# Extra TensorE filler matmuls in the first two groups of the FFN phase

A Trainium2 kernel in raw Bass for eight cores, reviewed for correctness before it was run.

## The reference

~~~python
import numpy as np
import jax
import jax.numpy as jnp
def _softmax(x, axis=-1):
    return jax.nn.softmax(x, axis=axis)
def _gelu(x):
    return jax.nn.gelu(x, approximate=True)
def _silu(x):
    return jax.nn.silu(x)
def _sigmoid(x):
    return jax.nn.sigmoid(x)
def _layernorm(x, axis=-1, eps=1e-5):
    m = jnp.mean(x, axis=axis, keepdims=True)
    v = jnp.var(x, axis=axis, keepdims=True)
    return (x - m) / jnp.sqrt(v + eps)
def _scatter_add(tgt, idx, src, axis=0):
    return tgt.at[idx].add(src)
def _segment_sum(src, seg, n):
    return jax.ops.segment_sum(src, seg, n)
kernel_name = 'mk_seq_preln_d1_jaxref_1024_4d04ab'
def setup_inputs(seed: int = 0):
    np.random.seed(seed)
    _w = jnp.asarray
    def _L0_attn_setup():
        import jax, jax.numpy as jnp
        import numpy as np
        B, S, D = (2, 2048, 1024)
        H = 16
        DH = D // H
        key = jax.random.key(seed)
        k1, k2, k3, k4 = jax.random.split(key, 4)
        scale = 0.02
        x = jax.random.normal(k1, (B, S, D), dtype=jnp.float32)
        W_query = jax.random.normal(k2, (D, D), dtype=jnp.float32) * scale
        W_key = jax.random.normal(k3, (D, D), dtype=jnp.float32) * scale
        W_value = jax.random.normal(k4, (D, D), dtype=jnp.float32) * scale
        return {'x': x, 'W_query': W_query, 'W_key': W_key, 'W_value': W_value}
    _L0_attn_in = _L0_attn_setup()
    def _L0_ffn_setup():
        import jax, jax.numpy as jnp
        import numpy as np
        B, S, D_MODEL, D_HIDDEN = (4, 2048, 1024, 4096)
        def act_quant(x):
            scale = 127.0 / jnp.clip(jnp.max(jnp.abs(x), axis=-1, keepdims=True), 1e-05)
            return jnp.clip(jnp.round(x * scale), -128, 127) / scale
        def weight_quant(w):
            scale = 1.0 / jnp.clip(jnp.mean(jnp.abs(w)), 1e-05)
            return jnp.clip(jnp.round(w * scale), -1, 1) / scale
        def bit_linear(x, w):
            xq = x + jax.lax.stop_gradient(act_quant(x) - x)
            wq = w + jax.lax.stop_gradient(weight_quant(w) - w)
            return jnp.einsum('bsd,hd->bsh', xq, wq)
        def depthwise_conv1d(x_bcl, w, b):
            y = jax.lax.conv_general_dilated(x_bcl, w, window_strides=(1,), padding=[(1, 1)], dimension_numbers=('NCH', 'OIH', 'NCH'), feature_group_count=x_bcl.shape[1])
            return y + b[None, :, None]
        key = jax.random.key(seed)
        ks = jax.random.split(key, 5)
        lim1 = 1.0 / np.sqrt(D_MODEL)
        lim2 = 1.0 / np.sqrt(D_HIDDEN)
        limc = 1.0 / np.sqrt(3.0)
        return {'x': jax.random.normal(ks[0], (B, S, D_MODEL), dtype=jnp.float32), 'w1': jax.random.uniform(ks[1], (D_HIDDEN, D_MODEL), jnp.float32, -lim1, lim1), 'conv_w': jax.random.uniform(ks[2], (D_HIDDEN, 1, 3), jnp.float32, -limc, limc), 'conv_b': jax.random.uniform(ks[3], (D_HIDDEN,), jnp.float32, -limc, limc), 'w2': jax.random.uniform(ks[4], (D_MODEL, D_HIDDEN), jnp.float32, -lim2, lim2)}
    _L0_ffn_in = _L0_ffn_setup()
    _d = {
        "L0_attn_x": _L0_attn_in["x"],
        "L0_attn_W_query": _L0_attn_in["W_query"],
        "L0_attn_W_key": _L0_attn_in["W_key"],
        "L0_attn_W_value": _L0_attn_in["W_value"],
        "L0_ffn_w1": _L0_ffn_in["w1"],
        "L0_ffn_conv_w": _L0_ffn_in["conv_w"],
        "L0_ffn_conv_b": _L0_ffn_in["conv_b"],
        "L0_ffn_w2": _L0_ffn_in["w2"],
    }
    _x0 = _d["L0_attn_x"]
    _d["L0_attn_x"] = jax.random.normal(jax.random.fold_in(jax.random.key(seed), 1), (8, 2048, 1024), dtype=_x0.dtype)
    del _x0
    return _d
def reference(L0_attn_x, L0_attn_W_query, L0_attn_W_key, L0_attn_W_value, L0_ffn_w1, L0_ffn_conv_w, L0_ffn_conv_b, L0_ffn_w2):
    def _L0_attn_ref(x, W_query, W_key, W_value):
        import jax, jax.numpy as jnp
        import numpy as np
        B, S, D = (2, 2048, 1024)
        H = 16
        DH = D // H
        b, n, d_in = x.shape
        q = (x @ W_query).reshape(b, n, H, DH).transpose(0, 2, 1, 3)
        k = (x @ W_key).reshape(b, n, H, DH).transpose(0, 2, 1, 3)
        v = (x @ W_value).reshape(b, n, H, DH).transpose(0, 2, 1, 3)
        scores = jnp.einsum('bhqd,bhkd->bhqk', q, k)
        causal = jnp.tril(jnp.ones((n, n), dtype=bool))
        scores = jnp.where(causal, scores, -jnp.inf)
        weights = jax.nn.softmax(scores / jnp.sqrt(jnp.float32(DH)), axis=-1)
        ctx = jnp.einsum('bhqk,bhkd->bhqd', weights, v)
        return ctx.transpose(0, 2, 1, 3).reshape(b, n, H * DH)
    def _L0_ffn_ref(x, w1, conv_w, conv_b, w2):
        import jax, jax.numpy as jnp
        import numpy as np
        B, S, D_MODEL, D_HIDDEN = (4, 2048, 1024, 4096)
        def act_quant(x):
            scale = 127.0 / jnp.clip(jnp.max(jnp.abs(x), axis=-1, keepdims=True), 1e-05)
            return jnp.clip(jnp.round(x * scale), -128, 127) / scale
        def weight_quant(w):
            scale = 1.0 / jnp.clip(jnp.mean(jnp.abs(w)), 1e-05)
            return jnp.clip(jnp.round(w * scale), -1, 1) / scale
        def bit_linear(x, w):
            xq = x + jax.lax.stop_gradient(act_quant(x) - x)
            wq = w + jax.lax.stop_gradient(weight_quant(w) - w)
            return jnp.einsum('bsd,hd->bsh', xq, wq)
        def depthwise_conv1d(x_bcl, w, b):
            y = jax.lax.conv_general_dilated(x_bcl, w, window_strides=(1,), padding=[(1, 1)], dimension_numbers=('NCH', 'OIH', 'NCH'), feature_group_count=x_bcl.shape[1])
            return y + b[None, :, None]
        h = bit_linear(x, w1)
        h = depthwise_conv1d(h.transpose(0, 2, 1), conv_w, conv_b)
        h = h.transpose(0, 2, 1)
        h = jax.nn.silu(h)
        return bit_linear(h, w2)
    x = L0_attn_x
    x = x + _L0_attn_ref(_layernorm(x, axis=-1), L0_attn_W_query, L0_attn_W_key, L0_attn_W_value)
    x = x + _L0_ffn_ref(_layernorm(x, axis=-1), L0_ffn_w1, L0_ffn_conv_w, L0_ffn_conv_b, L0_ffn_w2)
    return x
~~~

## The kernel before

This version passed the check below.

Parts that the change does not touch are left out, as marked.

~~~python
from contextlib import ExitStack
import numpy as np
import concourse.bass as bass
import concourse.mybir as mybir
from concourse.bass_utils import run_bass_kernel_spmd
F32 = mybir.dt.float32
BF16 = mybir.dt.bfloat16
F16 = mybir.dt.float16
F8 = mybir.dt.float8e4
AF = mybir.ActivationFunctionType
ALU = mybir.AluOpType
AX = mybir.AxisListType
S = 2048
D = 1024
H = 16
DH = 64
HID = 4096
NCORES = 8
NT = S // 128
GRP = 256
NGRP = S // GRP
VW = DH + 1
QD = 4 * GRP
HR = 12
NP = 8
UN = 40
NU = NP * UN
RP = 8
FIRST = (0, 4, 12, 24)
PM = 3
# ... lines 31 to 40 left out
def build_program():
    nc = bass.Bass("TRN2", target_bir_lowering=False)
    x_h = nc.dram_tensor("x", [S, D], F32, kind="ExternalInput").ap()
    wqk_h = nc.dram_tensor("wqk", [NP, 2, 128, D], F32, kind="ExternalInput").ap()
    wv_h = nc.dram_tensor("wv", [D, D], F32, kind="ExternalInput").ap()
    w1q_h = nc.dram_tensor("w1q", [8, 128, HID], F32, kind="ExternalInput").ap()
    w2p_h = nc.dram_tensor("w2p", [128, 32 * D], F32, kind="ExternalInput").ap()
    convw_h = nc.dram_tensor("convw", [128, 96], F32, kind="ExternalInput").ap()
    convb_h = nc.dram_tensor("convb", [128, 32], F32, kind="ExternalInput").ap()
    idbf_h = nc.dram_tensor("idbf", [128, 128], BF16, kind="ExternalInput").ap()
    idf_h = nc.dram_tensor("idf", [128, 128], F32, kind="ExternalInput").ap()
    mask_h = nc.dram_tensor("mask", [128, 128], BF16, kind="ExternalInput").ap()
    negm_h = nc.dram_tensor("negm", [128, 128], BF16, kind="ExternalInput").ap()
    onesb_h = nc.dram_tensor("onesb", [128, 1], BF16, kind="ExternalInput").ap()
    onesf_h = nc.dram_tensor("onesf", [128, 1], F32, kind="ExternalInput").ap()
    onesrow_h = nc.dram_tensor("onesrow", [1, 128], F32, kind="ExternalInput").ap()
    out_h = nc.dram_tensor("out", [S, D], F32, kind="ExternalOutput").ap()
    x1scr = nc.dram_tensor("x1scr", [S, D], F32, kind="Internal").ap()
    t1scr = nc.dram_tensor("t1scr", [8, 128, HID], F8, kind="Internal").ap()
    t2scr = nc.dram_tensor("t2scr", [128, 32 * D], F8, kind="Internal").ap()
    es = ExitStack()
    with es:
        def sem(name):
            return es.enter_context(nc.semaphore(name))
        def sb(name, shape, dt, at=es):
            return at.enter_context(nc.sbuf_tensor(name, shape, dt))
        def ps(name, shape, dt, at=es):
            return at.enter_context(nc.psum_tensor(name, shape, dt))
# ... lines 69 to 137 left out
        a_own = sem("a_own")
        idbf = sb("idbf_s", [128, 128], BF16)
        idf = sb("idf_s", [128, 128], F32)
        maskt = sb("mask_s", [128, 128], BF16)
# ... lines 142 to 182 left out
        PT = sb("PT", [128, RP * 1024], BF16, esA2)
# ... lines 184 to 191 left out
        hqb = sb("hqb", [128, 32 * GRP], F16, esB)
        xqT = sb("xqT", [128, 8 * (S + 2)], BF16, esB)
        w1b = sb("w1b", [128, 3 * 8 * 512], F8, esB)
        xqf = sb("xqf", [128, 2 * D], F16, esB)
# ... lines 196 to 209 left out
        psM = [ps(f"psM{i}", [128, 512], F32, esB) for i in range(4)]
        psO = [ps(f"psO{i}", [128, 512], F32, esB) for i in range(2)]
        esB.close()
        block = es.enter_context(nc.Block())
        BEFORE = {7: 0, 9: 1, 12: 2, 13: 3, 14: 4, 15: 5}
        STEPS = []
# ... lines 216 to 218 left out
        NSTEP = 64
        MAGIC = 12582912.0
# ... lines 221 to 255 left out
        SCALED = {2: (0, 1), 3: (2,), 4: (3, 4), 5: (5,), 6: (6,), 7: (7,)}
        ROUNDED = {3: (0, 1), 4: (2,), 5: (3, 4), 6: (5,), 7: (6,)}
# ... lines 258 to 268 left out
        def _(e):
# ... lines 270 to 278 left out
            def load_w(k):
# ... lines 280 to 286 left out
                e.dma_start(out=wbuf_slot(k), in_=src).then_inc(d_wb[k % 2], 16)
            e.dma_start(out=idbf[:], in_=idbf_h[:]).then_inc(d_id, 16)
            load_x(0)
            load_wv(0)
# ... lines 291 to 387 left out
        def _(e):
# ... lines 389 to 450 left out
            def place_guards():
                e.wait_ge(t_qk, 8 * NP)
                ap = xqT[:].rearrange("p (c s) -> p c s", s=S + 2)
                e.memset(ap[:, :, 0:1], 0.0)
                e.memset(ap[:, :, S + 1:S + 2], 0.0).then_inc(g_guard, 1)
# ... lines 456 to 546 left out
        def _(e):
            def turn_ln(st):
# ... lines 549 to 551 left out
                for c in range(8):
                    at = (st % 2) * D + 128 * c
                    inst = e.transpose(psTr[st % 2][:, 128 * c:128 * (c + 1)],
                                       lnst[:, at:at + 128], idbf[:])
                inst.then_inc(t_lntr, 1)
            def values(st):
# ... lines 558 to 573 left out
                            start=(kc == 0), stop=(kc == 7))
                    inst.then_inc(t_v, 1)
            def project(c, w, half, bank):
                hp = c // 4
                if half == 0:
                    e.wait_ge(g_wqk, 2 * hp + w + 1)
                    if w == 0 and c >= 1:
                        e.wait_ge(v_q, c)
                    if w == 0 and c >= 4:
                        e.wait_ge(a_k, c)
                    if w == 1 and c >= 4:
                        e.wait_ge(v_q, c + 1)
                    if w == 1 and c >= 1:
                        e.wait_ge(a_k, c)
                for kc in range(4 * half, 4 * half + 4):
                    at = ((hp % 2) * 2 + w) * D + 128 * kc
                    x0 = S * kc + 512 * (c % 4)
                    inst = e.matmul(bank[:], wqkb[:, at:at + 128],
                                    ln1T[:, x0:x0 + 512],
                                    start=(kc == 0), stop=(kc == 7))
                if half == 1:
                    inst.then_inc(t_qk, 1)
            def norms(d):
                e.wait_ge(g_sq, 4 * (d + 1))
                if d >= 1:
                    e.wait_ge(a_c, d)
                if d in (6, 10):
                    e.wait_ge(v_fin, 3 if d == 6 else 6)
                for k in range(16):
                    inst = e.matmul(psN[:, k:k + 1],
                                    sqb[:, 128 * k:128 * (k + 1)],
                                    onesb[:, 0:1], start=True, stop=True,
                                    skip_group_check=True)
                inst.then_inc(t_nrm, 1)
            def turn_norms(d):
                e.wait_ge(v_nmx, d + 1)
                for k in range(4):
                    inst = e.transpose(psN[0:1, 128 * k:128 * (k + 1)],
                                       nmx[:, k:k + 1], idf[:])
                inst.then_inc(t_nrt, 1)
            def spread_bound(d):
                e.wait_ge(v_prod, d + 1)
                e.matmul(psN[:, 300:302], onesrow[0:1, :], nrm[0:1, 4:6],
                         start=True, stop=True).then_inc(t_cb, 1)
            def weight_sum(f):
                e.wait_ge(v_fin, 3 * f + 1)
                e.wait_ge(a_c, 6 if f == 0 else 10)
                e.matmul(psN[0:1, 308:309], onesf[:, 0:1], smalls[:, 30:31],
                         start=True, stop=True).then_inc(t_fin, 1)
            def spread_scale_w(f):
                e.wait_ge(v_fin, 3 * f + 2)
                e.matmul(psN[:, 309:310], onesrow[0:1, :], nrm[0:1, 9:10],
                         start=True, stop=True)
                e.matmul(psN[:, 310:311], onesrow[0:1, :], nrm[0:1, 8:9],
                         start=True, stop=True).then_inc(t_fin, 1)
            def scores(u):
                hp, t, kc = unit_of(u)
                j = max(0, kc - 4 * t)
                qk = (qkE, qkO)[hp % 2]
                k0 = S + 128 * kc
                q0 = 512 * t + 128 * j
                n = 512 - 128 * j
                if u >= 2:
                    e.wait_ge(a_exp, u - 1)
                bP = psS[u % 2]
                masked = hp >= PM and kc >= 4 * t
                for h in range(2):
                    inst = e.matmul(bP[:, 512 * h + 128 * j:512 * (h + 1)],
                                    qk[64 * h:64 * (h + 1), k0:k0 + 128],
                                    qk[64 * h:64 * (h + 1), q0:q0 + n],
                                    start=True, stop=not masked,
                                    tile_position=(64 * h, 0),
                                    skip_group_check=True)
                if masked:
                    for h in range(2):
                        at = 512 * h + 128 * j
                        inst = e.matmul(bP[:, at:at + 128], idbf[:], negm[:],
                                        start=False, stop=True,
                                        skip_group_check=True)
                inst.then_inc(t_sc, 1)
            def context(u):
                hp, t, kc = unit_of(u)
                j = max(0, kc - 4 * t)
                if kc == 0 and 4 * hp + t >= 1:
                    e.wait_ge(v_epi, 4 * hp + t)
                if kc >= 4 * t and hp < PM:
                    e.wait_ge(g_mask, 4 * (4 * hp + t) + j + 1)
                else:
                    e.wait_ge(a_exp, u + 1)
                for h in range(2):
                    v0 = (kc * H + 2 * hp + h) * VW
                    for m in range(j, 4):
                        p0 = 512 * h + 128 * m
                        inst = e.matmul(
                            psPV[:, 512 * h + VW * m:512 * h + VW * (m + 1)],
                            pt_unit(u)[:, p0:p0 + 128], vaug[:, v0:v0 + VW],
                            start=(kc == 0 and m == 0),
                            stop=(kc == 4 * t + 3 and m == 3),
                            skip_group_check=True)
                inst.then_inc(t_pv, 1)
            def filler(s):
                if s == 0:
                    e.wait_ge(v_q, 4 * NP)
                    e.wait_ge(a_k, 4 * NP)
                if s == 9:
                    e.wait_ge(a_c, 2 * NP)
                e.matmul((psQK, psN)[s >= 9][:], idbf[:], vaug[:, 0:512],
                         start=True, stop=True, skip_group_check=True)
            def transpose_xq(st):
                e.wait_ge(g_xqs, st + 1)
                if st == 0:
                    e.wait_ge(v_q, 4 * NP)
                    e.wait_ge(a_k, 4 * NP)
                if st >= 1:
                    e.wait_ge(a_xqT, st)
                for c in range(8):
                    at = (st % 2) * D + 128 * c
                    inst = e.transpose(psTb[:, 128 * c:128 * (c + 1)],
                                       xqs[:, at:at + 128], idbf[:])
                inst.then_inc(t_xqtr, 1)
            e.wait_ge(d_id, 16)
            turn_ln(0)
            turn_ln(1)
            for st in range(NT):
                values(st)
                if st + 2 < NT:
                    turn_ln(st + 2)
                if st % 4 == 3:
                    c = st // 4
                    e.wait_ge(v_lnT, st + 1)
                    project(c, 0, 0, psQK)
                    project(c, 0, 1, psQK)
                    project(c, 1, 0, psK)
                    project(c, 1, 1, psK)
                if st == 5:
                    e.wait_ge(d_const, 96)
                if st == 9:
                    norms(0)
                if st == 10:
                    turn_norms(0)
                if st == 11:
                    spread_bound(0)
            e.wait_ge(v_v, NT)
            e.wait_ge(a_v, NT)
            e.wait_ge(v_q, 4)
            e.wait_ge(a_k, 4)
            for slot in range(NU + 6):
                hp, s = divmod(slot, UN)
                if slot < NU:
                    if s in FIRST:
                        c = 4 * hp + FIRST.index(s)
                        e.wait_ge(v_q, c + 1)
                        e.wait_ge(a_k, c + 1)
                    scores(slot)
                if hp < NP - 1 and s % 10 in (0, 2, 5, 7):
                    c = 4 * (hp + 1) + s // 10
                    project(c, 0 if s % 10 < 5 else 1,
                            0 if s % 10 in (0, 5) else 1, psQK)
                if hp == NP - 1:
                    filler(s)
                for u in units_valued_in(slot):
                    context(u)
                if hp == NP - 1 and s in (28, 31, 34):
                    transpose_xq(s // 3 - 9)
                if hp < NP:
                    if s == 1:
                        norms(2 * hp + 1)
                    if s == 3:
                        turn_norms(2 * hp + 1)
                    if s == 6:
                        spread_bound(2 * hp + 1)
                if hp < NP - 1:
                    if s == 21:
                        norms(2 * hp + 2)
                    if s == 24:
                        turn_norms(2 * hp + 2)
                    if s == 29:
                        spread_bound(2 * hp + 2)
                if (hp, s) in ((2, 11), (4, 11)):
                    weight_sum(hp // 2 - 1)
                if (hp, s) in ((2, 16), (4, 16)):
                    spread_scale_w(hp // 2 - 1)
            e.wait_ge(a_exp, NU)
            def first(q):
                e.wait_ge(d_w1[q % 3], 16 * (q // 3 + 1))
                if q % 8 == 0:
                    e.wait_ge(a_xqT, min(2 * (q // 8) + 3, NT))
                for j in range(4):
                    n = 4 * q + j
                    if n >= 4:
                        e.wait_ge(a_tB, n - 3)
                        e.wait_ge(v_tap, n - 3)
                    for kc in range(8):
                        at = (q % 3) * 4096 + 512 * kc + 128 * j
                        x0 = (S + 2) * kc + GRP * (q // 8)
                        inst = e.matmul(psM[j][:, 0:GRP + 2],
                                        w1b[:, at:at + 128],
                                        xqT[:, x0:x0 + GRP + 2],
                                        start=(kc == 0), stop=(kc == 7))
                    inst.then_inc(t_mm1, 1)
            def second(g, b):
                m, n, half = b // 4, (b // 2) % 2, b % 2
                o = 4 * g + 2 * m + n
                if half == 0:
                    e.wait_ge(v_hq, 8 * g + 4)
                    if o >= 2:
                        e.wait_ge(v_epi2, o - 1)
                else:
                    e.wait_ge(v_hq, 8 * g + 8)
                for kc in range(16 * half, 16 * half + 16):
                    at = GRP * kc + 128 * m
                    inst = e.matmul(psO[n][:], hq_of(g)[:, at:at + 128],
                                    w2T[:, D * kc + 512 * n:
                                        D * kc + 512 * (n + 1)],
                                    start=(kc == 0), stop=(kc == 31))
                if half == 1:
                    inst.then_inc(t_mm2, 1)
            def turn_max(g):
                at = (g % 2) * GRP
                e.wait_ge(v_max, 8 * (g + 1))
                if g >= 1:
                    e.wait_ge(a_srow, g)
                e.transpose(psNb[:, 0:128], amf[:, at:at + 128], idf[:])
                e.transpose(psNb[:, 128:256], amf[:, at + 128:at + 256],
                            idf[:]).then_inc(t_amx, 1)
            def spread_scale(g):
                e.wait_ge(v_dg, g + 1)
                e.matmul(psNb[:, 256:512], onesq[:], dg[:], start=True,
                         stop=True).then_inc(t_bc, 1)
            e.wait_ge(g_guard, 1)
            for G in range(NGRP + 2):
                for b in range(8):
                    if G < NGRP:
                        first(8 * G + b)
                    if b == 1 and 1 <= G <= NGRP:
                        turn_max(G - 1)
                    if b == 2 and 1 <= G <= NGRP:
                        spread_scale(G - 1)
                    if G == 2 and b == 0:
                        e.wait_ge(d_w2, 64)
                    if G >= 2:
                        second(G - 2, b)
                    if b == 5 and G < 7:
                        transpose_xq(2 * G + 3)
                    if b == 6 and G < 6:
                        transpose_xq(2 * G + 4)
        @block.scalar
        def _(e):
            own = 0
            def norm1(st):
                nonlocal own
                a = 8 * (st % 4)
                e.wait_ge(v_eps, st + 1)
                e.activation(out=lnA[:, a + 4:a + 5], in_=lnA[:, a + 2:a + 3],
                             func=AF.Ln).then_inc(a_own, 1)
                own += 1
                e.wait_ge(a_own, own)
                e.activation(out=lnA[:, a + 5:a + 6], in_=lnA[:, a + 4:a + 5],
                             func=AF.Exp, scale=-0.5).then_inc(a_own, 1)
                own += 1
                e.wait_ge(a_own, own)
                e.activation(out=lnA[:, a + 6:a + 7], in_=lnA[:, a + 3:a + 4],
                             func=AF.Identity,
                             scale=lnA[:, a + 5:a + 6]).then_inc(a_own, 1)
                own += 1
                e.wait_ge(a_own, own)
                if st >= 2:
                    e.wait_ge(t_lntr, st - 1)
                e.activation(out=lnst[:, (st % 2) * D:(st % 2 + 1) * D],
                             in_=x1_tile(st), func=AF.Identity,
                             scale=lnA[:, a + 5:a + 6],
                             bias=lnA[:, a + 6:a + 7]).then_inc(a_ln, 1)
            def cast_wv(n):
                e.wait_ge(d_wv[n], 16)
                e.activation(out=Wvb[:, 2 * n * D:(2 * n + 1) * D],
                             in_=wvst[:, 2 * n * D:(2 * n + 1) * D],
                             func=AF.Identity).then_inc(a_wv, 1)
            def place_v(st):
                n = 2 * st + 1
                e.wait_ge(t_v, n + 1)
                at = (st * H + 8) * VW
                e.activation(
                    out=vaug[:, at:at + 8 * VW].rearrange(
                        "p (h w) -> p h w", w=VW)[:, :, 0:DH],
                    in_=psV[n % 3][:].rearrange("p (h w) -> p h w", w=DH),
                    func=AF.Identity).then_inc(a_v, 1)
            def rstd2(i):
                nonlocal own
                n = len(batch(i))
                e.wait_ge(v_eps2, i + 1)
                e.activation(out=lcol(i, 5, n), in_=lcol(i, 4, n),
                             func=AF.Ln).then_inc(a_own, 1)
                own += 1
                e.wait_ge(a_own, own)
                e.activation(out=lcol(i, 6, n), in_=lcol(i, 5, n), func=AF.Exp,
                             scale=-0.5).then_inc(a_rstd2, 1)
            def round_xq(i, j):
                st = batch(i)[j]
                e.wait_ge(v_lnc, i + 1)
                xs = tokens(e, st)
                if st >= 2:
                    e.wait_ge(g_xqs, st - 1)
                if st == 0:
                    e.wait_ge(t_sc, UN * (NP - 1))
                    e.wait_ge(t_nrm, 2 * NP)
                e.activation(out=xqf[:, (st % 2) * D:(st % 2 + 1) * D],
                             in_=xs, func=AF.Identity, scale=lcol(i, 8, 3)[:, j:j + 1],
                             bias=lcol(i, 9, 3)[:, j:j + 1]).then_inc(a_xqf, 1)
            def place_xqT(st):
                e.wait_ge(t_xqtr, st + 1)
                e.activation(
                    out=xqT[:].rearrange("p (c s) -> p c s", s=S + 2)[
                        :, :, 1 + 128 * st:1 + 128 * (st + 1)],
                    in_=psTb[:].rearrange("p (c w) -> p c w", w=128),
                    func=AF.Identity).then_inc(a_xqT, 1)
            def place_k(c, bank):
                e.wait_ge(t_qk, 2 * c + 2)
                e.activation(out=k_chunk(c), in_=bank[:],
                             func=AF.Identity).then_inc(a_k, 1)
            def bound_root(d):
                nonlocal own
                e.wait_ge(t_cb, d + 1)
                e.activation(out=cbc[:, 0:2], in_=psN[:, 300:302],
                             func=AF.Ln).then_inc(a_own, 1)
                own += 1
                e.wait_ge(a_own, own)
                if d >= 1:
                    e.wait_ge(v_bias, d)
                e.activation(out=cbc[:, 2:4], in_=cbc[:, 0:2], func=AF.Exp,
                             scale=0.5).then_inc(a_c, 1)
            def exponent(u):
                hp, t, kc = unit_of(u)
                j = max(0, kc - 4 * t)
                it = 4 * hp + t
                if kc == 0:
                    e.wait_ge(v_bias, it // 2 + 1)
                if u >= RP:
                    e.wait_ge(t_pv, u - RP + 1)
                e.wait_ge(t_sc, u + 1)
                e.activation(
                    out=pt_unit(u).rearrange("p (h w) -> p h w", w=512)[
                        :, :, 128 * j:512],
                    in_=psS[u % 2][:].rearrange("p (h w) -> p h w", w=512)[
                        :, :, 128 * j:512],
                    func=AF.Exp, scale=0.125,
                    bias=nbias[:, it % 8:it % 8 + 1]).then_inc(a_exp, 1)
            norm1(0)
            cast_wv(0)
            cast_wv(1)
            norm1(1)
            cast_wv(2)
            cast_wv(3)
            norm1(2)
            e.wait_ge(g_vones, 1)
            for st in range(NT):
                place_v(st)
                if st + 3 < NT:
                    norm1(st + 3)
                if st % 4 == 3:
                    place_k(st // 4, psK)
                if st == 11:
                    bound_root(0)
            for slot in range(NU):
                hp, s = divmod(slot, UN)
                exponent(slot)
                if hp < NP - 1 and s % 10 == 8:
                    place_k(4 * (hp + 1) + s // 10, psQK)
                if s == 6:
                    bound_root(2 * hp + 1)
                if hp < NP - 1 and s == 29:
                    bound_root(2 * hp + 2)
                if hp == NP - 1:
                    if s == 21:
                        rstd2(0)
                    if s in (23, 24, 25):
                        round_xq(0, s - 23)
                    if s in (28, 31, 34):
                        place_xqT(s // 3 - 9)
            attention_over(e)
            e.wait_ge(d_conv, 32)
            def taps(q):
                if q >= HR:
                    e.wait_ge(v_hq, q - HR + 1)
                if q >= 2:
                    e.wait_ge(g_add, 4 * (q - 1))
                for j in range(4):
                    hh = 4 * (q % 8) + j
                    e.wait_ge(t_mm1, 4 * q + j + 1)
                    e.activation(out=hs_quad(q)[:, GRP * j:GRP * (j + 1)],
                                 in_=psM[j][:, 2:GRP + 2], func=AF.Identity,
                                 scale=convw[:, 3 * hh + 2:3 * hh + 3],
                                 bias=convb[:, hh:hh + 1])
                    e.activation(out=tb_quad(q)[:, GRP * j:GRP * (j + 1)],
                                 in_=psM[j][:, 0:GRP], func=AF.Identity,
                                 scale=convw[:, 3 * hh:3 * hh + 1]
                                 ).then_inc(a_tB, 1)
            def silu(q):
                e.wait_ge(g_add, 4 * (q + 1))
                e.activation(out=hs_quad(q), in_=hs_quad(q),
                             func=AF.Silu).then_inc(a_silu, 1)
            def place_srow(g):
                e.wait_ge(t_bc, g + 1)
                if g >= 2:
                    e.wait_ge(g_mul, 8 * (g - 1))
                e.activation(out=srow[:, (g % 2) * GRP:(g % 2 + 1) * GRP],
                             in_=psNb[:, 256:512],
                             func=AF.Identity).then_inc(a_srow, 1)
            for G in range(NGRP + 1):
                for b in range(8):
                    if b == 6 and G < 7:
                        place_xqT(2 * G + 3)
                    if b == 7 and G < 6:
                        place_xqT(2 * G + 4)
                    if G < NGRP:
                        taps(8 * G + b)
                    if 1 <= 8 * G + b <= 8 * NGRP:
                        silu(8 * G + b - 1)
                    if b == 2 and G >= 1:
                        place_srow(G - 1)
                    if b == 2 and G < 7:
                        rstd2(G + 1)
                    if b == 3 and G < 7:
                        round_xq(G + 1, 0)
                    if b == 4 and G < 6:
                        round_xq(G + 1, 1)
        @block.vector
        def _(e):
            own = 0
            def done(inst):
                nonlocal own
                inst.then_inc(v_own, 1)
                own += 1
            def settled():
# ... lines 1007 to 1097 left out
            def weight_step(k):
                wsl = wbuf_slot(k)
                wbuf_landed(e, k)
                if k < 32:
                    e.tensor_reduce(smalls[:, 32 + k:33 + k], wsl, AX.X, ALU.add,
                                    apply_absolute_value=True).then_inc(v_ws, 1)
                    return
                i = k - 32
# ... lines 1106 to 1140 left out
            def stats(i, j):
# ... lines 1142 to 1149 left out
                done(e.tensor_reduce(lcol(i, 3, 3)[:, j:j + 1], xs, AX.X,
                                     ALU.max, negate=True))
            def mean_of(i, n):
                at = 48 * (i % 2)
# ... lines 1154 to 1268 left out
            def widen_max(q):
# ... lines 1270 to 1273 left out
                if q % 8 == 0:
                    if q >= 16:
                        e.wait_ge(t_amx, q // 8 - 1)
                    e.tensor_reduce(top, rows, AX.X, ALU.max,
                                    apply_absolute_value=True
                                    ).then_inc(v_max, 1)
                else:
                    e.wait_ge(v_max, q)
                    done(e.tensor_reduce(amx[:], rows, AX.X, ALU.max,
                                         apply_absolute_value=True))
                    settled()
                    e.tensor_tensor(top, top, amx[:], ALU.max
# ... lines 1286 to 1315 left out
            def add_out(o):
# ... lines 1317 to 1322 left out
                e.wait_ge(v_deq, g + 1)
                e.scalar_tensor_tensor(xsl, psO[n][:], amc[:, dq:dq + 1], xsl,
                                       ALU.mult, ALU.add).then_inc(v_epi2, 1)
            for G in range(NGRP + 2):
# ... lines 1327 to 1354 left out
_PROG_CACHE = {}
# ... lines 1356 to 1359 left out
def make_inputs(L0_attn_x, L0_attn_W_query, L0_attn_W_key, L0_attn_W_value,
# ... lines 1361 to 1379 left out
    convb = np.ascontiguousarray(cb.reshape(32, 128).T)
    idbf = np.eye(128, dtype=ml_dtypes.bfloat16)
    idf = np.eye(128, dtype=np.float32)
    mask = np.triu(np.ones((128, 128), dtype=np.float32)).astype(
# ... lines 1384 to 1389 left out
    shared = dict(wqk=wqk, wv=wv, w1q=w1q, w2p=w2p, convw=convw,
                  convb=convb, idbf=idbf, idf=idf, mask=mask, negm=negm, onesb=onesb,
                  onesf=onesf, onesrow=onesrow)
    in_maps = []
# ... lines 1394 to 1408 left out
~~~

## The change

The FFN phase starts with two groups in which TensorE runs only the first linear layer and waits often on the convolution taps. The change fills those gaps with dependency-free bf16 matmuls of the identity against the first 384 columns of `xqT`, so that the array's clock stays at its full rate. The products go to `psO[0]`, the output accumulator that `second` does not use until group 2, where its own `start=True` overwrites them. Nothing reads the filler's result.

~~~diff
--- before.py
+++ after.py
@@ -770,8 +770,12 @@
                                         w1b[:, at:at + 128],
                                         xqT[:, x0:x0 + GRP + 2],
                                         start=(kc == 0), stop=(kc == 7))
                     inst.then_inc(t_mm1, 1)
+            def fill_group():
+                for k in range(10):
+                    e.matmul(psO[0][:, 0:384], idbf[:], xqT[:, 0:384],
+                             start=True, stop=True, skip_group_check=True)
             def second(g, b):
                 m, n, half = b // 4, (b // 2) % 2, b % 2
                 o = 4 * g + 2 * m + n
                 if half == 0:
@@ -802,8 +806,10 @@
                          stop=True).then_inc(t_bc, 1)
             e.wait_ge(g_guard, 1)
             for G in range(NGRP + 2):
                 for b in range(8):
+                    if 1 <= 8 * G + b < 16:
+                        fill_group()
                     if G < NGRP:
                         first(8 * G + b)
                     if b == 1 and 1 <= G <= NGRP:
                         turn_max(G - 1)
~~~

## The check

The check is the build for the chip, then a run in the instruction-level simulator with its race detector on. The run must end, and the outputs must be finite and agree with the reference within bounds. The ways it can end:

A. it passes
B. a data race: two accesses to the same memory (SBUF, PSUM or DRAM) that nothing orders, a PSUM bank conflict among them
C. a semaphore race: a wait that different increments can meet, or an increment or clear that is not ordered with a wait and can change what the wait sees
D. deadlock or hang: instructions wait on each other for ever, whether the build finds the cycle, the simulator stops, or the run times out
E. NaN or inf turns up in an output or on the way
F. wrong values: finite, but they differ from the reference by more than the check allows
G. a read of memory that was never written or still holds another tile's data, or an access out of bounds
H. the build refuses the kernel: no space, an operand or instruction that the hardware rules do not allow, or a check of the builder such as low-precision accumulation
I. the chip stops the program with an error

## The review, before the run

**What is added.** `fill_group` issues ten matmuls into `psO[0][:, 0:384]`. It runs before `first(8 * G + b)` for indices 1 to 15. It has no wait and no increment, so no semaphore count moves.

**Operand `xqT[:, 0:384]`.** Column 0 is the guard, covered by `e.wait_ge(g_guard, 1)` ahead of the loop. Columns 1 to 383 lie in token tiles 0, 1 and 2, since tile `st` fills `1 + 128 * st` to `128 * (st + 1)`. `first(0)` runs before the first filler and waits for `a_xqT` at `min(2 * 0 + 3, NT)` = 3, so all three tiles are there. Tile 3 starts at column 385, and each tile is placed once, so no later write touches the range. Safe.

**Operand `idbf`.** Loaded once and covered by `e.wait_ge(d_id, 16)`. Safe.

**Shapes and dtypes.** Both operands are bf16 with K=128 and M=128. N=384 in fp32 is 1536 bytes, inside one 2 KiB bank. Safe.

**`psO[0]` against `second` and `add_out`.** The fillers end at index 15 and `second(0, 0)` starts at 16 on the same engine. Its `start=(kc == 0)` opens a new group, so filler data cannot leak in. `add_out` reads `psO` only for finished output groups. Safe.

**`psO[0]` against its previous owner.** This is the doubtful place. `psM` (four banks) and `psO` (two) come from `esB`, which reuses the attention phase's PSUM. There the two `psS` tensors take four banks (1024 fp32 each) and `psPV` takes two. The PE stream guards the entry to `psM` with `e.wait_ge(a_exp, NU)`, which is the wait that frees `psS`. So `psM` most likely lies on `psS` and `psO` on `psPV`. The allocation lines are not shown, but the reverse order would make `first(0)` write over `psPV` with no visible `v_epi` wait.

The last reader of `psPV` is VectorE's epilogue for iteration 31, which signals `v_epi` = 32. The highest `v_epi` value that TensorE waits for is in `context`: `e.wait_ge(v_epi, 4 * hp + t)`, which is 31 before iteration 31 begins.

In the old code `psO` was first written in `second(0, 0)`, after `e.wait_ge(v_hq, 8 * g + 4)`. VectorE raises `v_hq` after its epilogues, so that wait carried the ordering.

The first filler, at index 1, has behind it, after the attention loop, only `e.wait_ge(a_exp, NU)`, `e.wait_ge(g_guard, 1)` and the waits of `first(0)`:
- `a_exp` ≥ 320 comes from ScalarE and says nothing about the epilogue.
- `a_xqT` ≥ 3 comes from `place_xqT(2)` at slot s=34, before attention ends. It needs tokens 0 to 383, so iteration 28's epilogue.
- `g_guard` depends on `t_qk`.
- `d_w1[0]` ≥ 16 is a weight load. `w1b` sits between `xqT` (free after `t_qk`) and `xqf`, whose first write waits on `t_sc` ≥ `UN * (NP - 1)` and `t_nrm`. That region appears free before the last epilogue, so the load need not follow it.
- For q=0, `n >= 4` never holds, so `a_tB` and `v_tap` are not waited on.

From index 2 onward the fillers are ordered, because `first(1)` has waited for `v_tap` ≥ 1, which VectorE raises after its epilogues. Only the group at index 1 is exposed: ten PE writes to the bank of `psPV` head 0 while VectorE may still be reading it. Time favours the epilogue, since `first(0)` issues 32 matmuls in between, but time is not an order. On the chip a PE write against a VectorE read in the same bank and quadrant is a collision (the Trainium skill, PSUM page).

**What would clear it.** If the hidden `d_w1` load waits for the end of attention including `v_epi` 32, or if the hidden PSUM order differs, the kernel passes.

**Deadlock, NaN, build.** Fillers wait on nothing, their values are finite, and `skip_group_check=True` is already used for other fillers.

Least trust: the first `fill_group()` at `8 * G + b == 1`, writing `psO[0]`.

A 0.19, B 0.74, C 0.01, D 0.01, E 0.005, F 0.02, G 0.01, H 0.01, I 0.005

Forecast: B

## The result

The version failed with a data race.

~~~text
PsumBankConflict: PSUM bank conflict (core 0): PE WRITE(psO0) and the earlier DVE READ(psPV) both use PSUM bank 6, partitions 0-31, and nothing orders them: the earlier instruction is DVE instruction #519 and engine PE is only synchronized with DVE instructions through #517. Two engines may not access one 2048-byte PSUM bank within the same 32-partition quadrant at the same time, reads included and whether or not their bytes overlap (here partitions 0-127 on DVE and 0-127 on PE): the bank is one single-ported RAM per partition and the hardware does not arbitrate. On trn2 the NEFF runs to completion and NRT reports TRAINIUM_NC_ERROR_TYPE_PSUM_COLLISION (NRT_EXEC_COMPLETED_WITH_ERR, code 1004), a colliding read can return corrupted data and a colliding Activation or DVE write is mostly dropped; measured for every pairing of a PE write, an Activation read or write and a DVE read or write in one block, clean across quadrants and across banks. Order the two with a semaphore wait, or put them on different banks. (neuron-cc's scheduler fences such pairs, in a pass concourse does not run; Tile serializes the accesses to each PSUM bank.)
Prior Instruction I-15264 : DVE TensorTensor out=[dt.float32@ctx_set+512:[[1024, 128], [128, 4], [1, 64]]] in=[dt.float32@psPV_set:[[1024, 128], [65, 4], [1, 64]], dt.float32@recb_set:[[8, 128], [1, 4], [0, 64]]] op=AluOpType.mult 
Current Instruction I-7627 :  PE Matmult out=[dt.float32@psO0_set:[[512, 128], [1, 384]]] in=[dt.bfloat16@xqT_set:[[16400, 128], [1, 384]], dt.bfloat16@idbf_s_set:[[128, 128], [1, 128]]] start_tensor_calc=True stop_tensor_calc=True tile_size=(128, 128) tile_position=(0, 0) 
~~~

## The repair

A later version passed the same check. Against the failing version:

~~~diff
--- before.py
+++ after.py
@@ -801,18 +801,20 @@
                 e.transpose(psNb[:, 128:256], amf[:, at + 128:at + 256],
                             idf[:]).then_inc(t_amx, 1)
             def spread_scale(g):
                 e.wait_ge(v_dg, g + 1)
                 e.matmul(psNb[:, 256:512], onesq[:], dg[:], start=True,
                          stop=True).then_inc(t_bc, 1)
             e.wait_ge(g_guard, 1)
             for G in range(NGRP + 2):
                 for b in range(8):
+                    if 8 * G + b == 1:
+                        e.wait_ge(v_epi, 4 * NP)
                     if 1 <= 8 * G + b < 16:
                         fill_group()
                     if G < NGRP:
                         first(8 * G + b)
                     if b == 1 and 1 <= G <= NGRP:
                         turn_max(G - 1)
                     if b == 2 and 1 <= G <= NGRP:
                         spread_scale(G - 1)
                     if G == 2 and b == 0:
~~~

## Why

**The fault.** `fill_group` writes a PSUM bank that VectorE may still be reading for attention, and TensorE has no wait that covers the last read.

The write is `e.matmul(psO[0][:, 0:384], idbf[:], xqT[:, 0:384], ...)`. The tool shows that `psO0` lies in PSUM bank 6, where `psPV` lies during attention. The earlier access is a VectorE `TensorTensor` with `op=AluOpType.mult`. It reads `psPV_set` from offset 0 with the pattern `[65, 4], [1, 64]` and multiplies by `recb`. This is the head 0 half of an attention epilogue.

**Which epilogue is open.** On TensorE the last reuse of `psPV` is guarded in `context` by `e.wait_ge(v_epi, 4 * hp + t)`. The highest value is 4 · 7 + 3 = 31, taken before the first context matmul of iteration 31. That covers iterations 0 to 30. The epilogue of iteration 31 comes after TensorE's own last context matmuls, and no later wait on `v_epi` exists on TensorE in the failing version.

**What TensorE waits for before the first filler.** The filler first runs at `8 * G + b == 1`, after `first(0)`. The waits between the end of the attention loop and that point are:
- `e.wait_ge(a_exp, NU)`, which comes from ScalarE's exponents and precedes the epilogue;
- `e.wait_ge(g_guard, 1)`, which follows `t_qk`;
- `e.wait_ge(d_w1[q % 3], 16 * (q // 3 + 1))`, which is 16 for q = 0, a weight load;
- `e.wait_ge(a_xqT, min(2 * (q // 8) + 3, NT))`, which is 3, the count once the third token tile is placed; ScalarE places it at s = 34 of the last attention pass, before its last exponents.

For q = 0, n runs from 0 to 3, so `if n >= 4` never holds and neither `a_tB` nor `v_tap` is awaited. The tool states the outcome: TensorE "is only synchronized with DVE instructions through #517", and the read is #519.

**Why the older version passed.** There `psO` was first written in `second(0, 0)` at G = 2, behind `v_tap` waits in `first` and `e.wait_ge(v_hq, 8 * g + 4)`. By their names VectorE gives these signals in the FFN phase; the lines that raise them are left out. The filler moved the first write of `psO[0]` to index 1, ahead of all of them.

**The bytes overlap too.** The read covers columns up to 65 · 3 + 63 = 258 of the bank, and the filler writes columns 0 to 383. The filler could therefore also overwrite context sums that had not yet been read.

**The repair.** It adds two lines: `if 8 * G + b == 1:` and `e.wait_ge(v_epi, 4 * NP)`. The value is 32, which is the count after the last epilogue. The wait stands before the first `fill_group()`, and TensorE runs in program order, so one wait covers the later fillers as well. It is a real ordering between reader and writer, so it cures the fault, and the run passed. The context matmuls that feed iteration 31 stand earlier in TensorE's stream, so the wait does not hold them back, and the passing run shows that no deadlock arose. Both lines belong to the cure and nothing else changed.

**What stays open.** The lines that raise `v_epi` are left out, so the exact instruction that carries the increment is not visible; the passing run shows that 32 comes late enough. The message does not say which trip issued the reported filler, nor which wait supplies #517. That the fillers from index 2 on were already ordered through `v_tap` follows from the printed waits only if VectorE raises `v_tap` after its epilogues, and it was not run separately.

## On a chip

The fault is real on a chip if the two accesses meet in time: the Trainium skill's PSUM page says a TensorE write against a VectorE read in one bank and quadrant raises a collision error with status 1004 and mostly corrupts the read. A filler that came just before the read would also replace attention sums, since the columns overlap (from the code and the tool's access patterns). Whether they meet is not run; 32 matmuls of `first(0)` lie in between and make it less likely, but do not rule it out.

## The review in hindsight

The review was right, in letter and in place. The deciding step was to ask who owned `psO[0]` before the FFN phase, and then to compare the highest `v_epi` that TensorE awaits, 31, with the 32 that the last epilogue needs. It then went through the waits between the attention loop and index 1 and found none that visibly carried the order, with the hidden `d_w1` load left as the one doubt. It inferred from tensor sizes and from `e.wait_ge(a_exp, NU)` that `psO` lies on `psPV`, and the tool confirmed the overlap in bank 6.

One small gap: the review described the hazard as a bank collision only. Columns 0 to 383 of the filler against four runs of `VW` = 65 columns per head show that the bytes overlap as well, so the filler could also destroy unread sums.

## What to carry to other kernels

When a dummy or warm-up matmul is given a PSUM tensor that is "not used yet", look up which tensor held that bank in the phase before, and find the wait that covers its last reader. Moving the first write of a buffer earlier can step in front of waits that had ordered it only by accident. Compare the highest semaphore value awaited with the value after the last use: a guard placed before each reuse stops one short of the final one.
